# A change to a kernel

A Trainium2 kernel in Tile for eight cores. Each change is traced through the code before it is run; then its result is given, and at the end why.

## The inputs

From the reference program:

~~~python
kernel_name = 'mk_conv_preact_d1_conv_nchw128_r4_14a504'
_drawn_inputs = setup_float32
def setup_float32(seed: int=0):
    np.random.seed(seed)
    _w = jnp.asarray
    def _rec_inputs():
        import jax
        import jax.numpy as jnp
        _gk = jax.random.key(0)
        x = -0.0003957 + 1 * jax.random.normal(jax.random.fold_in(_gk, 1), (32, 32, 56, 56), jnp.float32)
        return x
    x = _rec_inputs()
    def _L0_conv_setup():
        import jax, jax.numpy as jnp
        import numpy as np
        DILATED_KS = (7, 7)
        SCALING = 1.0
        GROUPS = 1
        STRIDE = (1, 1)
        PADDING = (3, 3)
        def construct_kernel(weight, P):
            Hk, Wk = DILATED_KS
            lim_h, lim_w = (Hk // 2, Wk // 2)
            O, Cg, K = weight.shape
            ph = jnp.clip(P[0] * SCALING, -lim_h, lim_h) + lim_h
            pw = jnp.clip(P[1] * SCALING, -lim_w, lim_w) + lim_w
            ih = jnp.floor(ph).astype(jnp.int32)
            iw = jnp.floor(pw).astype(jnp.int32)
            rh = ph - ih
            rw = pw - iw
            cidx = jnp.broadcast_to(jnp.arange(Cg)[:, None], (Cg, K))
            kern = jnp.zeros((O, Cg, Hk, Wk), dtype=weight.dtype)
            corners = [(0, 0, (1 - rh) * (1 - rw)), (0, 1, (1 - rh) * rw), (1, 0, rh * (1 - rw)), (1, 1, rh * rw)]
            for di, dj, frac in corners:
                kern = kern.at[:, cidx, ih + di, iw + dj].add(weight * frac[None], mode='drop')
            return kern
        key = jax.random.key(0)
        k1, k2, k3, k4 = jax.random.split(key, 4)
        x = jax.random.normal(k1, (32, 32, 56, 56), dtype=jnp.float32)
        weight = jax.random.normal(k2, (32, 32, 9), dtype=jnp.float32) * 0.05
        P = jax.random.normal(k3, (2, 32, 9), dtype=jnp.float32)
        bias = jax.random.normal(k4, (32,), dtype=jnp.float32) * 0.05
        return {'x': x, 'weight': weight, 'P': P, 'bias': bias}
    _L0_conv_all = _L0_conv_setup()
    _L0_conv_in = {k: v for k, v in _L0_conv_all.items() if k in ('weight', 'P', 'bias')}
    del _L0_conv_all
    return {'x': x, 'L0_conv_weight': _L0_conv_in['weight'], 'L0_conv_P': _L0_conv_in['P'], 'L0_conv_bias': _L0_conv_in['bias']}
def setup_float32(seed=0):
    import zlib
    import numpy as np
    out = dict(_drawn_inputs(seed))
    spreads = {}
    factors = {}
    for name, (base, spread) in spreads.items():
        noise = np.random.default_rng([zlib.crc32(name.encode()), seed]).standard_normal(out[name].shape)
        drawn = base * np.exp(spread * noise) if base else spread * noise
        out[name] = jnp.asarray(drawn.astype(out[name].dtype))
    for name, factor in factors.items():
        out[name] = (out[name] * factor).astype(out[name].dtype)
    return out
def setup_inputs():
    return {k: jnp.asarray(v).astype(jnp.bfloat16) for k, v in setup_float32(0).items()}
~~~

## The kernel

This version passes the check below.

~~~python
import numpy as np
import ml_dtypes
import concourse.bass as bass
from concourse import mybir
from concourse.libnrt import (
    PhysicalAddress,
    get_dma_mask_from_physical,
    logical_to_physical_core_id,
)
BF = mybir.dt.bfloat16
F32 = mybir.dt.float32
ALU = mybir.AluOpType
ACT = mybir.ActivationFunctionType
ENG = mybir.EngineType
CH = [8, 8, 10, 12, 12, 6]
NA = 12 * 56
WARM0, WARM1 = 12, 6
H = W = 56
HW = H * W
PW = 62
NP = 31
EPS = 1e-5
def input_shard_spec():
    return {"x": (("core_a", "core_b", "hbm"), None, None, None)}
def _consts():
    cols = {}
    parts = []
    at = 0
    def put(name, a):
        nonlocal at
        cols[name] = (at, at + a.shape[1])
        at += a.shape[1]
        full = np.zeros((128, a.shape[1]), np.float32)
        full[: a.shape[0]] = a
        parts.append(full)
    i1 = np.eye(34, dtype=np.float32)
    i2 = i1.copy()
    i2[:32] *= 0.25
    put("i1", i1)
    put("i2", i2)
    put("y", np.tile(np.arange(7, dtype=np.float32) - 3, (128, 1)))
    p = np.arange(128)
    c = p % 32
    put("sel", (c[:, None] == np.arange(32)[None, :]).astype(np.float32))
    g = (p // 32) % 2
    tau = np.arange(64) // 32
    o = np.arange(64) % 32
    diag = c[:, None] == o[None, :]
    put("m0", (diag & (g[:, None] == 1) & (tau[None, :] == 1)).astype(np.float32))
    put("m1", (diag & (g[:, None] == 0) & (tau[None, :] == 0)).astype(np.float32))
    b = p // 32
    half = p // 64
    put("rel", ((b[:, None] // 2 == half[None, :]) & (c[:, None] == c[None, :])).astype(np.float32))
    put("par", (b[:, None] % 2 == np.arange(2)[None, :]).astype(np.float32))
    return np.concatenate(parts, axis=1).astype(ml_dtypes.bfloat16), cols
def kernel(tc, ins, outs):
    nc = tc.nc
    x, wgt, P, bias = ins["x"], ins["L0_conv_weight"], ins["L0_conv_P"], ins["L0_conv_bias"]
    out = outs[0]
    cnp, ccol = _consts()
    cdram = nc.inline_tensor(cnp, "ktable")
    starts = [sum(CH[:k]) for k in range(len(CH))]
    K = len(CH)
    with (
        tc.sbuf_pool(name="s", bufs=1) as sp,
        tc.psum_pool(name="pw", bufs=1) as pw,
        tc.psum_pool(name="pc", bufs=7) as pc,
    ):
      with tc.manual_schedule(engines={ENG.PE, ENG.DVE, ENG.Activation, ENG.Pool, ENG.SP}):
        wp = sp.tile([34, 288], BF, name="wp")
        ct = sp.tile([128, cnp.shape[1]], BF, name="ct")
        xt = sp.tile([128, HW], BF, name="xt")
        bt = sp.tile([128, 1], BF, name="bt")
        xf = x[:].rearrange("b c h w -> (b c) (h w)")
        edges = [0, 12, 24, 40, 56]
        for q in range(4):
            u, v = edges[q] * W, edges[q + 1] * W
            nc.sync.dma_start(out=xt[:, u:v], in_=xf[:, u:v])
        nc.scalar.dma_start(out=wp[0:32, :], in_=wgt[:].rearrange("o c k -> o (c k)"))
        nc.scalar.dma_start(out=wp[32:34, :], in_=P[:].rearrange("o c k -> o (c k)"))
        nc.gpsimd.dma_start(out=ct[:], in_=cdram[:])
        for b in range(4):
            nc.sync.dma_start(out=bt[32 * b : 32 * b + 32, :], in_=bias[:].rearrange("(o u) -> o u", u=1))
        def cc_(name, p0=0, p1=128):
            u, v = ccol[name]
            return ct[p0:p1, u:v]
        warm = sp.tile([128, 352], BF, name="warm")
        nc.vector.memset(warm[:], 0.0)
        dummy = sp.tile([128, 1], F32, name="dummy")
        nc.vector.memset(dummy[:], 1.0)
        epst = sp.tile([128, 1], F32, name="epst")
        nc.vector.memset(epst[:], EPS)
        nc.scalar.activation(dummy[:], dummy[:], ACT.Sqrt)
        st = sp.tile([128, 30], F32, name="st")
        nc.vector.memset(st[:, 24:25], float(NA))
        nc.vector.memset(st[:, 27:28], float(NA))
        xh = sp.tile([128, 2, NP, PW], BF, name="xh")
        nc.gpsimd.memset(xh[:].rearrange("p b r w -> p (b r w)").bitcast(F32), 0.0)
        wps = [pc.tile([128, 512], F32, name=f"wps{a}", tag="c") for a in range(4)]
        def keep_warm(n):
            for _ in range(n):
                nc.tensor.matmul(wps[3][:, 0:224], warm[:, 224:352], warm[:, 0:224], start=True, stop=True)
        keep_warm(WARM0)
        wt = pw.tile([128, 3, 34], F32, name="wt")
        wv = wp[:].rearrange("p (c k) -> p k c", k=9)
        for s in range(3):
            for q in range(4):
                nc.tensor.matmul(wt[32 * q : 32 * q + 32, s, :], wv[:, min(4 * s + q, 8), :], cc_("i2" if s == 2 else "i1", 0, 34),
                                 start=True, stop=True, tile_position=(0, 32 * q))
        keep_warm(WARM1)
        pcl = sp.tile([128, 3, 2], F32, name="pcl")
        nc.vector.tensor_scalar(pcl[:], wt[:, :, 32:34], -3.0, 3.0, ALU.max, ALU.min)
        hat = sp.tile([128, 6, 7], F32, name="hat")
        nc.vector.tensor_tensor(
            hat[:],
            pcl[:].rearrange("p s d -> p (s d)").unsqueeze(2).to_broadcast([128, 6, 7]),
            cc_("y").unsqueeze(1).to_broadcast([128, 6, 7]),
            ALU.subtract,
        )
        up = sp.tile([128, 6, 7], F32, name="up")
        nc.vector.tensor_scalar(up[:], hat[:], -1.0, 1.0, ALU.mult, ALU.add)
        hm = sp.tile([128, 6, 7], F32, name="hm")
        nc.vector.scalar_tensor_tensor(hm[:], hat[:], 1.0, up[:], ALU.add, ALU.min)
        hv = hm[:].rearrange("p (s d) y -> p s d y", d=2)
        T = sp.tile([128, 3, 224], BF, name="T")
        hy = sp.tile([128, 3, 7], F32, name="hy")
        SY = sp.tile([128, 3, 7, 32], BF, name="SY")
        nc.gpsimd.tensor_scalar(hy[:], hv[:, :, 0, :], 0.0, None, ALU.max)
        for s in range(3):
            nc.gpsimd.tensor_tensor(
                SY[:, s],
                hy[:, s].unsqueeze(2).to_broadcast([128, 7, 32]),
                cc_("sel").unsqueeze(1).to_broadcast([128, 7, 32]),
                ALU.mult,
            )
            nc.vector.scalar_tensor_tensor(
                T[:, s].rearrange("p (x o) -> p x o", x=7),
                hv[:, s, 1, :].unsqueeze(2).to_broadcast([128, 7, 32]),
                0.0,
                wt[:, s, 0:32].unsqueeze(1).to_broadcast([128, 7, 32]),
                ALU.max,
                ALU.mult,
            )
        wfull = sp.tile([128, 4, 7, 2, 32], BF, name="wfull")
        for a in range(4):
            for tau in range(2):
                n = 2 * a + tau
                for s in range(3):
                    for q in range(4):
                        y = n - 1 + q % 2
                        dst = wps[a][32 * q : 32 * q + 32, 224 * tau : 224 * tau + 224]
                        if 0 <= y < 7:
                            nc.tensor.matmul(dst, SY[:, s, y], T[:, s], start=s == 0, stop=s == 2, tile_position=(0, 32 * q))
                        elif s == 0:
                            nc.tensor.matmul(dst, SY[:, s, 0], warm[:, 0:224], start=True, stop=True, tile_position=(0, 32 * q))
        def put_w(eng, a):
            src = wps[a][:, 0:448].rearrange("p (t x o) -> p x t o", t=2, x=7)
            if eng is nc.scalar:
                eng.copy(wfull[:, a], src)
            else:
                eng.tensor_copy(wfull[:, a], src)
        acc = sp.tile([128, 2, 2], F32, name="acc")
        junk = sp.tile([128, NA], BF, name="junk")
        for q in range(2):
            src = xt[:, NA * q : NA * q + NA]
            nc.scalar.activation(junk[:], src, ACT.Identity, bias=xt[:, 0:1], scale=-1.0, accum_out=acc[:, 0, q : q + 1])
            nc.scalar.activation(junk[:], src, ACT.Square, bias=xt[:, 0:1], scale=-1.0, accum_out=acc[:, 1, q : q + 1])
        sv = st[:, 24:30].rearrange("p (q k) -> p q k", k=3)
        sq = sp.tile([128, 2], F32, name="sq")
        xz = sp.tile([128, 1], F32, name="xz")
        nc.gpsimd.tensor_copy(xz[:], xt[:, 0:1])
        nc.gpsimd.tensor_scalar(sv[:, :, 1], acc[:, 0, :], -1.0 / NA, xz[:, 0:1], ALU.mult, ALU.add)
        nc.gpsimd.tensor_tensor(sq[:], acc[:, 0, :], acc[:, 0, :], ALU.mult)
        nc.gpsimd.tensor_scalar(sq[:], sq[:], -1.0 / NA, None, ALU.mult)
        nc.gpsimd.tensor_tensor(sv[:, :, 2], sq[:], acc[:, 1, :], ALU.add)
        for k in range(4):
            nc.vector.bn_stats(st[:, 6 * k : 6 * k + 6], xt[:, 2 * NA + 448 * k : 2 * NA + 448 * k + 448])
        mv = sp.tile([128, 2], F32, name="mv")
        nc.vector.bn_aggr(mv[:], st[:])
        put_w(nc.scalar, 0)
        std = sp.tile([128, 1], F32, name="std")
        nc.scalar.activation(std[:], mv[:, 1:2], ACT.Sqrt, bias=epst[:, 0:1])
        rstd = sp.tile([128, 1], F32, name="rstd")
        nc.vector.reciprocal(rstd[:], std[:])
        nmr = sp.tile([128, 1], F32, name="nmr")
        nc.vector.scalar_tensor_tensor(nmr[:], mv[:, 0:1], -1.0, rstd[:], ALU.mult, ALU.mult)
        xr = xt[:].rearrange("p (m g w) -> p m g w", g=2, w=W)
        def norm(eng, b, g, m0, m1):
            I, bp = b // 2, b % 2
            src = xr[32 * b : 32 * b + 32, m0:m1, 1 - g, :]
            off = 2 if g == 0 else 1
            p0 = 64 * I + 32 * g
            dst = xh[p0 : p0 + 32, bp, m0 + off : m1 + off, 3:59]
            ps = slice(32 * b, 32 * b + 32)
            if eng is nc.scalar:
                eng.activation(dst, src, ACT.Identity, bias=nmr[ps, 0:1], scale=rstd[ps, 0:1])
            else:
                eng.tensor_scalar(dst, src, mv[ps, 0:1], rstd[ps, 0:1], ALU.subtract, ALU.mult)
        def norm_range(m0, m1, plan):
            k = 0
            for b in range(4):
                for g in range(2):
                    norm({"v": nc.vector, "s": nc.scalar, "p": nc.gpsimd}[plan[k]], b, g, m0, m1)
                    k += 1
        norm_range(0, 7, "vspvvvsv")
        sdm = sp.tile([128, 2], BF, name="sdm")
        nc.gpsimd.tensor_scalar(sdm[:], cc_("par"), std[:, 0:1], None, ALU.mult)
        bm = sp.tile([128, 1], F32, name="bm")
        nc.gpsimd.tensor_tensor(bm[:], mv[:, 0:1], bt[:], ALU.add)
        put_w(nc.scalar, 1)
        put_w(nc.vector, 2)
        put_w(nc.scalar, 3)
        rel = pw.tile([128, 2], F32, name="rel", tag="wt")
        sIJ = sp.tile([128, 2], F32, name="sIJ")
        wc = sp.tile([128, 2, 2, 64], BF, name="wc")
        order = [(a, dx) for a in range(4) for dx in range(7) if not (dx == 3 and a in (1, 2))] + [(1, 3), (2, 3)]
        osb, rvn, rvf = [], [], []
        def residual_taps():
            nc.vector.tensor_copy(sIJ[:], rel[:])
            for J in range(2):
                for e in range(2):
                    nc.vector.scalar_tensor_tensor(
                        wc[:, J, e], cc_(f"m{e}"), sIJ[:, J : J + 1],
                        wfull[:, 1 + e, 3].rearrange("p t o -> p (t o)"), ALU.mult, ALU.add)
        def conv(k):
            n = CH[k]
            R0, npair = starts[k] // 2, n // 2
            N = npair * W
            ps2 = [pc.tile([128, 512], F32, name=f"cv{I}", tag="c") for I in range(2)]
            for i, (a, dx) in enumerate(order):
                if k == 0 and i == 4:
                    nc.tensor.matmul(rel[:], cc_("rel"), sdm[:], start=True, stop=True)
                    residual_taps()
                for I in range(2):
                    for J in range(2):
                        if dx == 3 and a in (1, 2):
                            lhsT = wc[64 * I : 64 * I + 64, J, a - 1, :]
                        else:
                            lhsT = wfull[64 * I : 64 * I + 64, a, dx].rearrange("p t o -> p (t o)")
                        rhs = xh[64 * I : 64 * I + 64, J, R0 + a : R0 + a + npair, dx : dx + W]
                        nc.tensor.matmul(
                            ps2[I][64 * J : 64 * J + 64, 0:N].rearrange("p (r w) -> p r w", w=W), lhsT, rhs,
                            start=i == 0, stop=i == len(order) - 1, tile_position=(64 * I, 64 * J))
            return ps2
        def evac(k, ps2):
            n = CH[k]
            N = n // 2 * W
            ok = sp.tile([128, n * W], BF, name=f"osb{k}")
            ov = ok[:].rearrange("p (r t w) -> p r t w", t=2, w=W)
            for J in range(2):
                for I in range(2):
                    b = 2 * I + J
                    for tau in range(2):
                        src = ps2[I][64 * J + 32 * tau : 64 * J + 32 * tau + 32, 0:N].rearrange("p (r w) -> p r w", w=W)
                        dst = ov[32 * b : 32 * b + 32, :, 1 - tau, :]
                        sc = bm[32 * b : 32 * b + 32, 0:1]
                        if I == 0:
                            nc.vector.tensor_scalar(dst, src, sc, None, ALU.add)
                        else:
                            nc.scalar.activation(dst, src, ACT.Identity, bias=sc, scale=1.0)
            osb.append(ok)
            rvn.append(sp.tile([128, 3, n * W], BF, name=f"rvn{k}"))
            rvf.append(sp.tile([128, 4, n * W], BF, name=f"rvf{k}"))
        for k in range(K):
            ps2 = conv(k)
            if k == 0:
                norm_range(7, 17, "vspvvspv")
                norm_range(17, 28, "vspvvspv")
            evac(k, ps2)
        of = out[:].rearrange("b c h w -> (b c) (h w)")
        orr = out[:].rearrange("(r b) c h w -> (b c) r (h w)", b=4)
        allrv = [r[:] for r in rvn + rvf]
        with tc.collective(replica_groups=[list(range(8))], shared_outs=allrv, sems=2 * K) as cc:
            for arm in tc.SwitchCoreId([ENG.Pool, ENG.SP], n=512):
                rank = arm.logical % 8
                root = arm.logical - rank
                me = arm.pa.phys
                phys = lambda lg: logical_to_physical_core_id(lg, arm.node_id_4, trn_type="TRN2")
                if rank != 0:
                    dst = phys(root)
                    pa = PhysicalAddress.from_phys(dst, node_id=arm.node_id_4)
                    mask = get_dma_mask_from_physical(me, dst)
                    for k in range(K):
                        slot = rvn[k][:, rank - 1] if rank < 4 else rvf[k][:, rank - 4]
                        cc.remote_dma(slot, osb[k][:], remote_sem=cc.sems[2 * k + (rank >= 4)],
                                      pid=pa.pnc, routing_id=pa.rid, dma_engine_mask=mask)
                else:
                    cc.wait_entry_barrier(synchronizes=allrv)
                    cnt = lambda rs: sum(bin(get_dma_mask_from_physical(phys(root + r), me)).count("1") for r in rs)
                    for k in range(K):
                        cc.wait_inc(cc.sems[2 * k], cnt(range(1, 4)), acquire=[rvn[k][:]])
                        cc.wait_inc(cc.sems[2 * k + 1], cnt(range(4, 8)), acquire=[rvf[k][:]])
                    for k, n in enumerate(CH):
                        a, b = starts[k] * W, (starts[k] + n) * W
                        nc.sync.dma_start(out=of[0:128, a:b], in_=osb[k][:])
                        nc.sync.dma_start(out=orr[:, 1:4, a:b], in_=rvn[k][:])
                        nc.sync.dma_start(out=orr[:, 4:8, a:b], in_=rvf[k][:])
~~~

## The check

Each version is built for the chip and then run in the instruction-level simulator with its race detector on. The run must end, and the outputs must be finite and agree with the reference within bounds. A version can fail by a data race, a semaphore race, a deadlock, NaN or inf, wrong values, a read of memory that it has not written, or a refusal by the build. The simulator fills memory that was never written with NaN and refuses most reads of bytes that still belong to an earlier tile. Tile gives a tile its slot at its first write; tiles of one tag take their slots in the order in which the code first writes them, while other ready work may be reordered; a deadlock over slots is found when the kernel is built.

## Change 1, to the kernel above

~~~diff
--- before.py
+++ after.py
@@ -2,6 +2,7 @@
 import ml_dtypes
 import concourse.bass as bass
 from concourse import mybir
+from concourse.masks import make_identity
 from concourse.libnrt import (
     PhysicalAddress,
     get_dma_mask_from_physical,
@@ -12,14 +13,18 @@
 ALU = mybir.AluOpType
 ACT = mybir.ActivationFunctionType
 ENG = mybir.EngineType
-CH = [8, 8, 10, 12, 12, 6]
-NA = 12 * 56
-WARM0, WARM1 = 12, 6
+CH = [8, 8, 8, 8, 6, 6, 6, 6]
 H = W = 56
 HW = H * W
 PW = 62
 NP = 31
 EPS = 1e-5
+XC = [0, 1120, 2240, HW]
+NA = 616
+ACOL = [0, 1120]
+BCOL = [(616, 1120), (1736, 2240), (2240, 2744), (2744, HW)]
+EARLY = 11
+WARM0, WARM1 = 12, 10
 def input_shard_spec():
     return {"x": (("core_a", "core_b", "hbm"), None, None, None)}
 def _consts():
@@ -30,28 +35,20 @@
         nonlocal at
         cols[name] = (at, at + a.shape[1])
         at += a.shape[1]
-        full = np.zeros((128, a.shape[1]), np.float32)
-        full[: a.shape[0]] = a
-        parts.append(full)
-    i1 = np.eye(34, dtype=np.float32)
-    i2 = i1.copy()
-    i2[:32] *= 0.25
-    put("i1", i1)
-    put("i2", i2)
-    put("y", np.tile(np.arange(7, dtype=np.float32) - 3, (128, 1)))
+        parts.append(a.astype(np.float32))
     p = np.arange(128)
     c = p % 32
-    put("sel", (c[:, None] == np.arange(32)[None, :]).astype(np.float32))
+    put("sel", c[:, None] == np.arange(32)[None, :])
+    b = p // 32
+    half = p // 64
+    put("rel", (b[:, None] // 2 == half[None, :]) & (c[:, None] == c[None, :]))
+    put("par", b[:, None] % 2 == np.arange(2)[None, :])
     g = (p // 32) % 2
     tau = np.arange(64) // 32
     o = np.arange(64) % 32
     diag = c[:, None] == o[None, :]
-    put("m0", (diag & (g[:, None] == 1) & (tau[None, :] == 1)).astype(np.float32))
-    put("m1", (diag & (g[:, None] == 0) & (tau[None, :] == 0)).astype(np.float32))
-    b = p // 32
-    half = p // 64
-    put("rel", ((b[:, None] // 2 == half[None, :]) & (c[:, None] == c[None, :])).astype(np.float32))
-    put("par", (b[:, None] % 2 == np.arange(2)[None, :]).astype(np.float32))
+    put("m0", diag & (g[:, None] == 1) & (tau[None, :] == 1))
+    put("m1", diag & (g[:, None] == 0) & (tau[None, :] == 0))
     return np.concatenate(parts, axis=1).astype(ml_dtypes.bfloat16), cols
 def kernel(tc, ins, outs):
     nc = tc.nc
@@ -70,17 +67,24 @@
         wp = sp.tile([34, 288], BF, name="wp")
         ct = sp.tile([128, cnp.shape[1]], BF, name="ct")
         xt = sp.tile([128, HW], BF, name="xt")
+        xr = sp.tile([128, 2, NP, W], BF, name="xr")
         bt = sp.tile([128, 1], BF, name="bt")
         xf = x[:].rearrange("b c h w -> (b c) (h w)")
-        edges = [0, 12, 24, 40, 56]
-        for q in range(4):
-            u, v = edges[q] * W, edges[q + 1] * W
+        def load_parity(lo, hi):
+            for J in range(2):
+                for I in range(2):
+                    for g in range(2):
+                        off = 2 - g
+                        u, v = max(lo, off), min(hi, off + 28)
+                        p0 = 64 * I + 32 * g
+                        nc.sync.dma_start(
+                            out=xr[p0 : p0 + 32, J, u:v],
+                            in_=x[2 * I + J].rearrange("c (m p) w -> c p m w", p=2)[:, 1 - g, u - off : v - off])
+        nc.scalar.dma_start(out=wp[0:32, :], in_=wgt[:].rearrange("o c k -> o (c k)"))
+        nc.gpsimd.dma_start(out=wp[32:34, :], in_=P[:].rearrange("o c k -> o (c k)"))
+        nc.gpsimd.dma_start(out=ct[:], in_=cdram[:])
+        for u, v in zip(XC, XC[1:]):
             nc.sync.dma_start(out=xt[:, u:v], in_=xf[:, u:v])
-        nc.scalar.dma_start(out=wp[0:32, :], in_=wgt[:].rearrange("o c k -> o (c k)"))
-        nc.scalar.dma_start(out=wp[32:34, :], in_=P[:].rearrange("o c k -> o (c k)"))
-        nc.gpsimd.dma_start(out=ct[:], in_=cdram[:])
-        for b in range(4):
-            nc.sync.dma_start(out=bt[32 * b : 32 * b + 32, :], in_=bias[:].rearrange("(o u) -> o u", u=1))
         def cc_(name, p0=0, p1=128):
             u, v = ccol[name]
             return ct[p0:p1, u:v]
@@ -91,48 +95,72 @@
         epst = sp.tile([128, 1], F32, name="epst")
         nc.vector.memset(epst[:], EPS)
         nc.scalar.activation(dummy[:], dummy[:], ACT.Sqrt)
+        idt = sp.tile([34, 34], BF, name="idt")
+        make_identity(nc, idt[:])
+        yc = sp.tile([128, 7], F32, name="yc")
+        for y in range(7):
+            nc.vector.memset(yc[:, y : y + 1], y - 3.0)
         st = sp.tile([128, 30], F32, name="st")
-        nc.vector.memset(st[:, 24:25], float(NA))
-        nc.vector.memset(st[:, 27:28], float(NA))
+        sv = st[:, 24:30].rearrange("p (q k) -> p q k", k=3)
+        nc.vector.memset(sv[:, :, 0], float(NA))
         xh = sp.tile([128, 2, NP, PW], BF, name="xh")
-        nc.gpsimd.memset(xh[:].rearrange("p b r w -> p (b r w)").bitcast(F32), 0.0)
+        xg = xh[:].rearrange("p j r w -> p (j r) w")
+        nc.vector.memset(xg[:, :, 0:3], 0.0)
+        nc.vector.memset(xg[:, :, 59:62], 0.0)
+        nc.vector.memset(xh[:, :, 0, 3:59], 0.0)
+        nc.vector.memset(xh[:, :, NP - 1, 3:59], 0.0)
+        for I in range(2):
+            nc.vector.memset(xr[64 * I : 64 * I + 32, :, 1], 0.0)
+            nc.vector.memset(xr[64 * I + 32 : 64 * I + 64, :, NP - 2], 0.0)
+        SY = sp.tile([128, 3, 9, 32], BF, name="SY")
+        nc.vector.memset(SY[:, :, 0], 0.0)
+        nc.vector.memset(SY[:, :, 8], 0.0)
         wps = [pc.tile([128, 512], F32, name=f"wps{a}", tag="c") for a in range(4)]
         def keep_warm(n):
             for _ in range(n):
                 nc.tensor.matmul(wps[3][:, 0:224], warm[:, 224:352], warm[:, 0:224], start=True, stop=True)
+        def bn(k):
+            u, v = BCOL[k]
+            nc.vector.bn_stats(st[:, 6 * k : 6 * k + 6], xt[:, u:v])
         keep_warm(WARM0)
-        wt = pw.tile([128, 3, 34], F32, name="wt")
+        small = pw.tile([128, 128], F32, name="small")
+        wt = small[:, 0:102].rearrange("p (s o) -> p s o", s=3)
+        rl = small[:, 104:108].rearrange("p (j k) -> p j k", j=2)
         wv = wp[:].rearrange("p (c k) -> p k c", k=9)
         for s in range(3):
             for q in range(4):
-                nc.tensor.matmul(wt[32 * q : 32 * q + 32, s, :], wv[:, min(4 * s + q, 8), :], cc_("i2" if s == 2 else "i1", 0, 34),
+                nc.tensor.matmul(wt[32 * q : 32 * q + 32, s, :], wv[:, min(4 * s + q, 8), :], idt[:],
                                  start=True, stop=True, tile_position=(0, 32 * q))
         keep_warm(WARM1)
         pcl = sp.tile([128, 3, 2], F32, name="pcl")
         nc.vector.tensor_scalar(pcl[:], wt[:, :, 32:34], -3.0, 3.0, ALU.max, ALU.min)
         hat = sp.tile([128, 6, 7], F32, name="hat")
-        nc.vector.tensor_tensor(
+        nc.gpsimd.tensor_tensor(
             hat[:],
             pcl[:].rearrange("p s d -> p (s d)").unsqueeze(2).to_broadcast([128, 6, 7]),
-            cc_("y").unsqueeze(1).to_broadcast([128, 6, 7]),
+            yc[:].unsqueeze(1).to_broadcast([128, 6, 7]),
             ALU.subtract,
         )
         up = sp.tile([128, 6, 7], F32, name="up")
-        nc.vector.tensor_scalar(up[:], hat[:], -1.0, 1.0, ALU.mult, ALU.add)
+        nc.gpsimd.tensor_scalar(up[:], hat[:], -1.0, 1.0, ALU.mult, ALU.add)
         hm = sp.tile([128, 6, 7], F32, name="hm")
+        bn(0)
         nc.vector.scalar_tensor_tensor(hm[:], hat[:], 1.0, up[:], ALU.add, ALU.min)
         hv = hm[:].rearrange("p (s d) y -> p s d y", d=2)
+        hy = sp.tile([128, 3, 7], F32, name="hy")
+        nc.gpsimd.tensor_scalar(hy[:], hv[:, :, 0, :], 0.0, None, ALU.max)
+        xz = sp.tile([128, 1], F32, name="xz")
         T = sp.tile([128, 3, 224], BF, name="T")
-        hy = sp.tile([128, 3, 7], F32, name="hy")
-        SY = sp.tile([128, 3, 7, 32], BF, name="SY")
-        nc.gpsimd.tensor_scalar(hy[:], hv[:, :, 0, :], 0.0, None, ALU.max)
         for s in range(3):
             nc.gpsimd.tensor_tensor(
-                SY[:, s],
+                SY[:, s, 1:8],
                 hy[:, s].unsqueeze(2).to_broadcast([128, 7, 32]),
                 cc_("sel").unsqueeze(1).to_broadcast([128, 7, 32]),
                 ALU.mult,
             )
+            if s == 0:
+                nc.gpsimd.tensor_copy(xz[:], xt[:, 0:1])
+        def put_T(s):
             nc.vector.scalar_tensor_tensor(
                 T[:, s].rearrange("p (x o) -> p x o", x=7),
                 hv[:, s, 1, :].unsqueeze(2).to_broadcast([128, 7, 32]),
@@ -142,17 +170,17 @@
                 ALU.mult,
             )
         wfull = sp.tile([128, 4, 7, 2, 32], BF, name="wfull")
-        for a in range(4):
-            for tau in range(2):
-                n = 2 * a + tau
-                for s in range(3):
-                    for q in range(4):
-                        y = n - 1 + q % 2
-                        dst = wps[a][32 * q : 32 * q + 32, 224 * tau : 224 * tau + 224]
-                        if 0 <= y < 7:
-                            nc.tensor.matmul(dst, SY[:, s, y], T[:, s], start=s == 0, stop=s == 2, tile_position=(0, 32 * q))
-                        elif s == 0:
-                            nc.tensor.matmul(dst, SY[:, s, 0], warm[:, 0:224], start=True, stop=True, tile_position=(0, 32 * q))
+        aord = [3, 2, 0, 1]
+        def sum_k(s):
+            for a in aord:
+                for tau in range(2):
+                    n = 2 * a + tau
+                    r0, r1 = (0, 128) if s < 2 else (32 * (n % 4), 32 * (n % 4) + 32)
+                    for I in range(2):
+                        nc.tensor.matmul(
+                            wps[a][64 * I : 64 * I + 64, 224 * tau : 224 * tau + 224],
+                            SY[r0:r1, s, n : n + 2].rearrange("p y c -> p (y c)"), T[r0:r1, s],
+                            start=s == 0 and tau == 0, stop=s == 2 and tau == 1, tile_position=(r0, 64 * I))
         def put_w(eng, a):
             src = wps[a][:, 0:448].rearrange("p (t x o) -> p x t o", t=2, x=7)
             if eng is nc.scalar:
@@ -162,75 +190,84 @@
         acc = sp.tile([128, 2, 2], F32, name="acc")
         junk = sp.tile([128, NA], BF, name="junk")
         for q in range(2):
-            src = xt[:, NA * q : NA * q + NA]
+            src = xt[:, ACOL[q] : ACOL[q] + NA]
             nc.scalar.activation(junk[:], src, ACT.Identity, bias=xt[:, 0:1], scale=-1.0, accum_out=acc[:, 0, q : q + 1])
             nc.scalar.activation(junk[:], src, ACT.Square, bias=xt[:, 0:1], scale=-1.0, accum_out=acc[:, 1, q : q + 1])
-        sv = st[:, 24:30].rearrange("p (q k) -> p q k", k=3)
+        relf = sp.tile([128, 128], F32, name="relf")
         sq = sp.tile([128, 2], F32, name="sq")
-        xz = sp.tile([128, 1], F32, name="xz")
-        nc.gpsimd.tensor_copy(xz[:], xt[:, 0:1])
-        nc.gpsimd.tensor_scalar(sv[:, :, 1], acc[:, 0, :], -1.0 / NA, xz[:, 0:1], ALU.mult, ALU.add)
-        nc.gpsimd.tensor_tensor(sq[:], acc[:, 0, :], acc[:, 0, :], ALU.mult)
-        nc.gpsimd.tensor_scalar(sq[:], sq[:], -1.0 / NA, None, ALU.mult)
-        nc.gpsimd.tensor_tensor(sv[:, :, 2], sq[:], acc[:, 1, :], ALU.add)
-        for k in range(4):
-            nc.vector.bn_stats(st[:, 6 * k : 6 * k + 6], xt[:, 2 * NA + 448 * k : 2 * NA + 448 * k + 448])
+        bn(1)
+        put_T(0)
+        put_T(1)
+        put_T(2)
+        bn(2)
+        bn(3)
+        nc.gpsimd.tensor_copy(relf[:], cc_("rel"))
+        nc.vector.tensor_scalar(sv[:, :, 1], acc[:, 0, :], -1.0 / NA, xz[:, 0:1], ALU.mult, ALU.add)
+        nc.vector.scalar_tensor_tensor(sq[:], acc[:, 0, :], -1.0 / NA, acc[:, 0, :], ALU.mult, ALU.mult)
+        nc.vector.tensor_tensor(sv[:, :, 2], sq[:], acc[:, 1, :], ALU.add)
         mv = sp.tile([128, 2], F32, name="mv")
         nc.vector.bn_aggr(mv[:], st[:])
+        rr = sp.tile([128, 2, 2], F32, name="rr")
+        nc.vector.tensor_tensor(
+            rr[:],
+            cc_("par").unsqueeze(2).to_broadcast([128, 2, 2]),
+            mv[:].unsqueeze(1).to_broadcast([128, 2, 2]),
+            ALU.mult,
+        )
+        for s in range(3):
+            sum_k(s)
+        nc.tensor.matmul(rl.rearrange("p j k -> p (j k)"), relf[:], rr[:].rearrange("p j k -> p (j k)"), start=True, stop=True)
+        std = sp.tile([128, 2], F32, name="std")
+        nc.scalar.activation(std[:], rl[:, :, 1], ACT.Sqrt, bias=epst[:, 0:1])
+        mn = sp.tile([128, 2], F32, name="mn")
+        nc.vector.tensor_copy(mn[:], rl[:, :, 0])
+        rstd = sp.tile([128, 2], F32, name="rstd")
+        nc.vector.reciprocal(rstd[:], std[:])
+        nmr = sp.tile([128, 2], F32, name="nmr")
+        def norm(eng, J, u, v):
+            src = xr[:, J, u:v]
+            dst = xh[:, J, u:v, 3:59]
+            if eng is nc.scalar:
+                eng.activation(dst, src, ACT.Identity, bias=nmr[:, J : J + 1], scale=rstd[:, J : J + 1])
+            else:
+                eng.tensor_scalar(dst, src, mn[:, J : J + 1], rstd[:, J : J + 1], ALU.subtract, ALU.mult)
+        load_parity(1, EARLY)
+        load_parity(EARLY, NP - 1)
+        nc.sync.dma_start(out=bt[:], in_=bias[:].rearrange("(u o) -> u o", u=1).to_broadcast([4, 32]).unsqueeze(2))
+        norm(nc.vector, 0, 1, 7)
+        norm(nc.vector, 1, 1, 7)
+        for I in range(2):
+            nc.vector.memset(xh[64 * I : 64 * I + 32, :, 1, 3:59], 0.0)
+        put_w(nc.scalar, 3)
+        put_w(nc.vector, 2)
         put_w(nc.scalar, 0)
-        std = sp.tile([128, 1], F32, name="std")
-        nc.scalar.activation(std[:], mv[:, 1:2], ACT.Sqrt, bias=epst[:, 0:1])
-        rstd = sp.tile([128, 1], F32, name="rstd")
-        nc.vector.reciprocal(rstd[:], std[:])
-        nmr = sp.tile([128, 1], F32, name="nmr")
-        nc.vector.scalar_tensor_tensor(nmr[:], mv[:, 0:1], -1.0, rstd[:], ALU.mult, ALU.mult)
-        xr = xt[:].rearrange("p (m g w) -> p m g w", g=2, w=W)
-        def norm(eng, b, g, m0, m1):
-            I, bp = b // 2, b % 2
-            src = xr[32 * b : 32 * b + 32, m0:m1, 1 - g, :]
-            off = 2 if g == 0 else 1
-            p0 = 64 * I + 32 * g
-            dst = xh[p0 : p0 + 32, bp, m0 + off : m1 + off, 3:59]
-            ps = slice(32 * b, 32 * b + 32)
-            if eng is nc.scalar:
-                eng.activation(dst, src, ACT.Identity, bias=nmr[ps, 0:1], scale=rstd[ps, 0:1])
-            else:
-                eng.tensor_scalar(dst, src, mv[ps, 0:1], rstd[ps, 0:1], ALU.subtract, ALU.mult)
-        def norm_range(m0, m1, plan):
-            k = 0
-            for b in range(4):
-                for g in range(2):
-                    norm({"v": nc.vector, "s": nc.scalar, "p": nc.gpsimd}[plan[k]], b, g, m0, m1)
-                    k += 1
-        norm_range(0, 7, "vspvvvsv")
-        sdm = sp.tile([128, 2], BF, name="sdm")
-        nc.gpsimd.tensor_scalar(sdm[:], cc_("par"), std[:, 0:1], None, ALU.mult)
+        put_w(nc.vector, 1)
+        nc.vector.scalar_tensor_tensor(nmr[:], mn[:], -1.0, rstd[:], ALU.mult, ALU.mult)
         bm = sp.tile([128, 1], F32, name="bm")
         nc.gpsimd.tensor_tensor(bm[:], mv[:, 0:1], bt[:], ALU.add)
-        put_w(nc.scalar, 1)
-        put_w(nc.vector, 2)
-        put_w(nc.scalar, 3)
-        rel = pw.tile([128, 2], F32, name="rel", tag="wt")
-        sIJ = sp.tile([128, 2], F32, name="sIJ")
         wc = sp.tile([128, 2, 2, 64], BF, name="wc")
-        order = [(a, dx) for a in range(4) for dx in range(7) if not (dx == 3 and a in (1, 2))] + [(1, 3), (2, 3)]
+        for J in range(2):
+            for e in range(2):
+                nc.vector.scalar_tensor_tensor(
+                    wc[:, J, e], cc_(f"m{e}"), std[:, J : J + 1],
+                    wfull[:, 1 + e, 3].rearrange("p t o -> p (t o)"), ALU.mult, ALU.add)
+        norm(nc.scalar, 0, 7, 11)
+        norm(nc.vector, 1, 7, 11)
+        def late_norm():
+            norm(nc.scalar, 0, 11, 19)
+            norm(nc.vector, 1, 11, 19)
+            norm(nc.scalar, 0, 19, 30)
+            norm(nc.vector, 1, 19, 30)
+            for I in range(2):
+                nc.vector.memset(xh[64 * I + 32 : 64 * I + 64, :, NP - 2, 3:59], 0.0)
+        order = [(a, dx) for a in aord for dx in range(7) if not (dx == 3 and a in (1, 2))] + [(1, 3), (2, 3)]
         osb, rvn, rvf = [], [], []
-        def residual_taps():
-            nc.vector.tensor_copy(sIJ[:], rel[:])
-            for J in range(2):
-                for e in range(2):
-                    nc.vector.scalar_tensor_tensor(
-                        wc[:, J, e], cc_(f"m{e}"), sIJ[:, J : J + 1],
-                        wfull[:, 1 + e, 3].rearrange("p t o -> p (t o)"), ALU.mult, ALU.add)
         def conv(k):
             n = CH[k]
             R0, npair = starts[k] // 2, n // 2
             N = npair * W
             ps2 = [pc.tile([128, 512], F32, name=f"cv{I}", tag="c") for I in range(2)]
             for i, (a, dx) in enumerate(order):
-                if k == 0 and i == 4:
-                    nc.tensor.matmul(rel[:], cc_("rel"), sdm[:], start=True, stop=True)
-                    residual_taps()
                 for I in range(2):
                     for J in range(2):
                         if dx == 3 and a in (1, 2):
@@ -264,8 +301,7 @@
         for k in range(K):
             ps2 = conv(k)
             if k == 0:
-                norm_range(7, 17, "vspvvspv")
-                norm_range(17, 28, "vspvvspv")
+                late_norm()
             evac(k, ps2)
         of = out[:].rearrange("b c h w -> (b c) (h w)")
         orr = out[:].rearrange("(r b) c h w -> (b c) r (h w)", b=4)
~~~

### Trace

1. Hunks in order.
- Import of `make_identity`. `CH` becomes eight chunks, `NA` becomes 616, and `XC`, `ACOL`, `BCOL`, `EARLY` are added.
- `_consts`: `i1`, `i2`, `y` and the padding go.
- Loads: new `xr` [128,2,31,56] and `load_parity`; `wp[32:34]` moves to the Pool queue; `xt` comes in three pieces.
- Setup: `idt`, `yc`, border memsets of `xh`, `xr` and `SY` (now 9 rows).
- PSUM: `small` (one bank of `pw`) holds `wt` and `rl`.
- Tap preparation moves partly to Pool; `put_T` and `bn` are split out.
- `sum_k` replaces the tap matmuls, with s outermost and s=2 on 32 rows.
- Statistics: `relf`, `rr`, an fp32 matmul into `rl`, and [128,2] `std`, `mn`, `rstd`, `nmr`.
- `norm` covers 128 partitions; `bt` is one broadcast DMA; `wc` is made before the conv.
- Conv loop: `late_norm`; tap order follows `aord`.

2. Chunks. 4·8+4·6 = 56. Starts are 0, 8, 16, 24, 32, 38, 44, 50, all even. The widest N is 4·56 = 224, inside 512. The last conv has R0=25, npair=3, a=3: rows 28..30, and NP=31. In bounds.

3. Statistics coverage. ACT takes columns 0..616 and 1120..1736. `BCOL` takes 616..1120, 1736..2240, 2240..2744 and 2744..3136. That sums to 1232+504·3+392 = 3136. Columns 0..24 of `st` come from four `bn` calls; 24..30 come from `sv[:, :, 0]`, `sv[:, :, 1]` and `sv[:, :, 2]`. Every byte that `bn_aggr` reads has a writer. The formula for `sq` is still -sum²/NA, and `acc[:, 1]` is added to it.

4. `xr` rows. For g=0 (off=2), `load_parity(1,11)` writes rows 2..10 from m 0..8, and `load_parity(11,30)` writes 11..29 from m 9..27. For g=1 (off=1) the rows are 1..10 and 11..28. The gaps are row 1 for g=0 and row 29 for g=1, closed by `nc.vector.memset(xr[64 * I : 64 * I + 32, :, 1], 0.0)` and its `NP - 2` partner.

5. Does a conv read an `xh` byte with no writer? Rows 0 and 30 and columns 0..2 and 59..61 are memset. Norms write rows 1..6, 7..10, 11..18 and 19..29. Conv 0 reads rows 0..6, conv 1 rows 4..10, and conv 2 starts at 8 and reaches 14, after `late_norm` in program order. The two rows normalised from zero padding are set to zero again: row 1 before conv 0, row 29 at the end of `late_norm`. Correct values.

6. Statistics exchange. `rel` selects equal c and equal half, and `par` selects b%2=J, so `rl[m,J,k]` is `mv` of batch 2·half+J, which is the batch in `xr[64I+32g+c, J]`. `relf` and `rr` are both fp32. `std` is read by ACT and `mn` by DVE from one bank; both read the tile `small`, and same-bank pairs of two engines within a tensor are serialised. No collision there.

7. Engine legality. The Pool instructions `hat`, `up`, `hy`, `SY`, `xz`, `relf` and `bm` have SBUF operands only; `pcl`, which reads PSUM, stays on DVE. `make_identity` has its body left out.

8. Can the engine orders form a cycle? DVE runs `pcl`, `bn(0)`, `hm` (needs Pool's `up`), `put_T`, aggregate, `rr`, `mn`. Pool runs `hat`, `up`, `hy` (needs `hm`), `SY`. PE runs `sum_k`, then `rl`, then conv. ACT runs accumulations, `std`, `put_w` 3 and 0, then a norm needing DVE's `nmr`. DVE reaches `nmr` after `put_w` 2 and 1, which need only `sum_k`. Acyclic. Slots: `wps` hold 4 of 7, conv 0 takes two, conv 1 takes the last plus a `wps` slot released after its `put_w`.

9. `bt`: the source is [4,32,1] and the destination [128,1], 128 elements each in the same order. Whether the builder accepts unequal shapes with equal counts is not shown; nothing is built on it.

10. `sum_k` accumulation bits. For s=0, a=3: tau 0 starts on each I, clearing the bank's bits in that half; tau 1 has `start` false, finds clear bits and overwrites columns 224..447. s=1 and s=2 add. For n=7, `SY[.., 7:9]` stays within 9 rows, and rows 0 and 8 are memset. For s=2 all four partition blocks hold tap 8, and one block of 32 at weight 1 replaces four at 0.25. Values are right if the writes land.

11. Which row tiles write a bank in s=2? The line is `r0, r1 = (0, 128) if s < 2 else (32 * (n % 4), 32 * (n % 4) + 32)` with `tile_position=(r0, 64 * I)`.
- First trip, a=3: n=6 gives r0=64, n=7 gives r0=96. The order is (64,0), (64,64), (96,0), (96,64), all into `wps[3]`.
- Middle trip, a=0: n=0 and n=1 give r0=0 and 32, into `wps[0]`.
- Last trip, a=1: n=2 and n=3 give r0=64 and 96, into `wps[1]`.

So in each bank, quadrants 0–1 are written by row tile r0 at columns 0..223, then two matmuls later by row tile r0+32 at columns 224..447.

12. Does anything order those two? Both are TensorE instructions on one queue, so only queue order stands between them. The Trainium skill's PSUM page states that two TensorE writes from different row tiles of one tiling mode into one bank × quadrant raise a collision at four or more columns, and that software must synchronise them. Disjoint columns do not help. Its tensor-engine page adds that matmuls on different row groups overlap, starting about 4 ns apart, so in-order completion does not separate 224-column streams. Tile gives two TensorE instructions queue order only, and that does not cover different row tiles. The only matmul between writes to one I-half is one to the other half; it is no wait.

13. Did the earlier code have this? Its tap matmuls all used row tile 0 with K=128, and its conv gives each row half its own tile, `ps2[I]`. The hazard is new, and no line closes it.

14. Weighing. Coverage, bits, slots and engine order close. What remains is the s=2 pass, where adjacent row tiles write one bank × quadrant unsynchronised on every `a`. It comes before any output, and the forecast is a PSUM bank conflict, reported as a race. The main doubts are whether the detector models a conflict between two TensorE writes and the unequal shapes of the `bt` DMA.

Verdict before the run: it fails with a data race (chance of passing: 36 in 100).

### Result

The version failed with a data race.

~~~text
concourse.bass_interp.WorkerRaceCondition: Worker process crashed during simulation: 1 (exit code 1), 2 (exit code 1), 3 (exit code 1), 4 (exit code 1), 5 (exit code 1), 6 (exit code 1), 7 (exit code 1), 8 (exit code 1)
Worker 1 raised bass_rust.PsumBankConflict: PSUM bank conflict (core 0): PE WRITE(wps3_153) and the earlier PE WRITE(wps3_153) both use PSUM bank 1, partitions 0-31, and nothing orders them: the earlier instruction is PE instruction #134 and engine PE is only synchronized with PE instructions through #48. PSUM collision: two Tensor Engine matmuls from different row tiles (stationary operands at SBUF partitions 64 and 96, tiling mode 32x64) write the same PSUM bank quadrant (partitions 0-63 and 0-63) without ordering. The PE array runs different row tiles of one tiling mode concurrently; on trn [cut]
Prior Instruction I-261 :  PE Matmult wait:S[DVE_88]>=28 out=[dt.float32@wps3_153_set:[[512, 64], [1, 224]]] in=[dt.bfloat16@T_201_set+43456:[[672, 32], [1, 224]], dt.bfloat16@SY_147_set+56064:[[864, 32], [1, 64]]] start_tensor_calc=False stop_tensor_calc=False tile_size=(32, 64) tile_position=(64, 0) ldweights=False  layer=timed_kernel
Current Instruction I-263 :  PE Matmult out=[dt.float32@wps3_153_set+224:[[512, 64], [1, 224]]] in=[dt.bfloat16@T_201_set+64960:[[672, 32], [1, 224]], dt.bfloat16@SY_147_set+83744:[[864, 32], [1, 64]]] start_tensor_calc=False stop_tensor_calc=True tile_size=(32, 64) tile_position=(96, 0) ldweights=False  layer=timed_kernel
Prior Instruction Traceback:
File "kernel.py", line 218, in kernel
sum_k(s)
File "kernel.py", line 180, in sum_k
nc.tensor.matmul(
~~~

## Trying a fix

Steps 11 and 12 found this fault. The cut message shows PE writing `wps3_153`, partitions 0-63, from row tiles 64 (n=6, I-261) and 96 (n=7, I-263) of mode 32x64, unordered. Each bank needs one row tile for both `tau`; choosing it by `a` supplies that and still spreads banks over row groups.

~~~diff
--- before.py
+++ after.py
@@ -176,5 +176,5 @@
                 for tau in range(2):
                     n = 2 * a + tau
-                    r0, r1 = (0, 128) if s < 2 else (32 * (n % 4), 32 * (n % 4) + 32)
+                    r0, r1 = (0, 128) if s < 2 else (32 * a, 32 * a + 32)
                     for I in range(2):
                         nc.tensor.matmul(
~~~

Banks 0 to 3 get row tiles 0, 32, 64 and 96, one each, so no two row tiles meet in a quadrant during the third pass. Every partition block holds tap 8, so the sums keep their values. The conv already separates row halves by PSUM tile. The patch adds no tile or instruction. The remaining risk is a fault hidden behind the conflict, in the statistics exchange, padding rows or later slot reuse. Chance of passing: 80 in 100.

The patched version passed the check.

The run confirms that one row tile per bank clears the conflict and that the check finds no second fault behind it; the patched version was not run on a chip. The patch cures the fault. It gives up only the overlap of the two `tau` writes within a tile; neighbouring values of `a` still use different row tiles. "Banks 0 to 3" is wrong as numbering: the message puts `wps3` in bank 1, so read `wps[0]` to `wps[3]`.

## Why change 1 failed

Different row tiles of one tiling mode run concurrently, so two of them may not write one PSUM bank × quadrant unsynchronised; this comes from the Trainium skill's PSUM page. Before the change the tap matmuls all had row tile 0. A chip would be harmed: that page records error 1004 for such writes at four or more fp32 columns, and these have 224.

The trace in hindsight. The forecast was right. Steps 11 and 12 decided it: they list the order of the row tiles in each bank and rightly refuse queue order as an ordering. The result settles the doubt in step 14 about the detector: it does report two PE writes. The unequal shapes of the `bt` DMA in step 9 are accepted too, since the patched version changes only one line of `sum_k`. Step 7 left the body of `make_identity` open; the patched version keeps that call and passes.

To carry over. When a change cuts a matmul's contraction to slices that use different row tiles, list for each PSUM bank and quadrant the row position of every matmul that writes it. Two different row tiles of one tiling mode that write one bank and quadrant need an ordering, even at disjoint columns.
